# A change to a kernel

A Trainium2 kernel in raw Bass. Each change is traced through the code before it is run; then its result is given, and at the end why.

## The inputs

The reference program's inputs, by name, type and shape:

~~~text
x: float32 [3125, 256]
src: int32 [100000]
dst: int32 [100000]
edge_attr_32: float32 [100000, 32]
edge_type_3: int32 [100000]
L0_gnn_W_layer: float32 [256, 256]
L0_gnn_b_layer: float32 [256]
L0_gnn_w_a1: float32 [1, 256]
L0_gnn_b_a1: float32 [1]
L0_gnn_w_a2: float32 [1, 256]
L0_gnn_b_a2: float32 [1]
L0_ffn_attention_mask: float32 [8, 1, 1, 256]
L0_ffn_wr: float32 [256, 1]
L0_ffn_br: float32 [1]
L0_ffn_w1: float32 [256, 1024]
L0_ffn_b1: float32 [1024]
L0_ffn_w2: float32 [1024, 256]
L0_ffn_b2: float32 [256]
L1_gnn_weights: float32 [3, 3, 256, 256]
L1_gnn_roots: float32 [3, 256, 256]
L1_gnn_biases: float32 [3, 256]
L1_gnn_edge_w: float32 [32, 256]
L1_gnn_edge_b: float32 [256]
L1_ffn_Wr: float32 [256, 8]
L1_ffn_br: float32 [8]
L1_ffn_W1: float32 [8, 256, 512]
L1_ffn_b1: float32 [8, 512]
L1_ffn_W2: float32 [8, 512, 256]
L1_ffn_b2: float32 [8, 256]
L1_ffn_gamma: float32 [256]
L1_ffn_beta: float32 [256]
~~~

## The kernel

This version passes the check below. Parts that the changes do not touch are left out, as marked.

~~~python
import math
from contextlib import ExitStack
import concourse.bass as bass
from concourse import mybir
FP32 = mybir.dt.float32
BF16 = mybir.dt.bfloat16
FP16 = mybir.dt.float16
INT32 = mybir.dt.int32
ALU = mybir.AluOpType
ACT = mybir.ActivationFunctionType
X_AXIS = mybir.AxisListType.X
ds = bass.ds
P = 128
# ... lines 14 to 19 left out
EP, EC = 125, 800
R = 3
# ... lines 22 to 27 left out
BKT_A, BKT_B = NT, R * NT
def slots_tiles(buckets):
    return -(-((E + buckets * (P - 1)) // P) // 8) * 8
TA, TB = slots_tiles(BKT_A), slots_tiles(BKT_B)
QB = TB // 4
TURN = 8
XG = 4
AHEAD = 4
# ... lines 36 to 39 left out
RANKED_BESIDE = RANKED_FIRST + PAIRS // 4
# ... lines 41 to 50 left out
def build(nc, t, out):
    ctx = ExitStack()
    with ctx:
# ... lines 54 to 56 left out
        def S(name):
            if name not in sems:
                sems[name] = ctx.enter_context(nc.semaphore(name))
            return sems[name]
# ... lines 61 to 79 left out
            def did(self, ins):
                ins.then_inc(S(self.name), 1)
                self.n += 1
            def settle(self):
                self.eng.wait_ge(S(self.name), self.n)
            def run(self, ins):
                self.did(ins)
                self.settle()
# ... lines 88 to 98 left out
        acc_mem = sb("acc_mem", [P, (BKT_B + 1) * AC])
        acc = acc_mem.rearrange("p (w c) -> p w c", c=AC)
        sort_mem = sb("sort_mem", [P, 7 * EC])
        keyB = sort_mem[:EP, 0:EC // 2].bitcast(BF16)
        itemB = sort_mem[:EP, EC // 2:5 * EC // 2].rearrange("p (c e) -> p c e", c=2)
        addrB = sort_mem[:, 5 * EC // 2:7 * EC // 2].bitcast(INT32)
        keyA = sort_mem[:EP, 7 * EC // 2:4 * EC].bitcast(BF16)
        dstm, segp, tileA = (sort_mem[:EP, (4 + k) * EC:(5 + k) * EC] for k in range(3))
# ... lines 107 to 113 left out
        iota = sb("iota", [P, P])
        iota_col = sb("iota_col", [P, 1])
        iota_b = sb("iota_b", [P, P], BF16)
        ident = sb("ident", [P, P])
# ... lines 118 to 124 left out
        raw = [acc_mem[:EP, k * EC:(k + 1) * EC].bitcast(INT32) for k in range(5)]
# ... lines 126 to 130 left out
        base_sb = acc_mem[:, o:o + 8 * BKT_B]; o += 8 * BKT_B
        base_r = acc_mem[:, o:o + EC]; o += EC
        base_p = [acc_mem[:, o + k * EC // 2:o + (k + 1) * EC // 2].bitcast(BF16) for k in range(3)]; o += 3 * EC // 2
        loA = acc_mem[:EP, o:o + EC // 2].bitcast(FP16); o += EC // 2
        iotaT = acc_mem[:, o:o + TB]; o += TB
        iota_h = acc_mem[:, o:o + TA // 2].bitcast(FP16); o += TA // 2
        winge = acc_mem[:, o:o + TB]; o += TB
        winbc = acc_mem[:, o:o + TB]; o += TB
        fill = acc_mem[:, o:o + 8 * RW]; o += 8 * RW
        prod = [acc_mem[:EP, o + k * 20 * BKT_A:o + (k + 1) * 20 * BKT_A] for k in range(2)]; o += 40 * BKT_A
        pick = acc_mem[:EP, o:o + 80].bitcast(BF16); o += 80
        slotf = acc_mem[:EP, 0:EC]
        lone = acc_mem[:EP, 0:AHEAD * 256].bitcast(FP16).rearrange("p (h k s) -> p h k s", h=AHEAD, k=4)
        lput = acc_mem[:EP, AHEAD * 256:AHEAD * 768].bitcast(FP16).rearrange("p (h k v s) -> p h k v s", h=AHEAD, k=4, v=2)
        acc_end = (BKT_B + 1) * AC
        EREC = acc_end - 80 * RW - 2 * 640
        assert o <= EREC, o
        erec = acc_mem[:, EREC:EREC + 80 * RW].rearrange("p (h c w) -> p h c w", h=4, c=20)
        attr_in = acc_mem[:EP, EREC + 80 * RW:acc_end].rearrange("p (h c f) -> p h c f", h=2, f=F_ATTR)
        late_mem = [sort_mem[:, 7 * EC // 2 + k * 20 * RW:7 * EC // 2 + (k + 1) * 20 * RW] for k in range(4)]
        late_mem += [z(1650, 20 * RW), sb("late_rec", [P, 20 * RW])]
        late_recs = [m_.rearrange("p (c w) -> p c w", w=RW) for m_ in late_mem]
        held = xnt_mem[:, 0:BKT_A * EC // 2].bitcast(BF16).rearrange("p (b c) -> p b c", b=BKT_A)
        kringL = z(2460, 768, BF16).rearrange("p (k c) -> p k c", k=4)
        prodL = [z(3228 + k * 384, 384)[:EP] for k in range(2)]
        slotgL = z(3996, 20)[:EP]
        slot_i, row_i = (z(4016 + k * 20, 20, INT32)[:EP] for k in range(2))
# ... lines 158 to 163 stand in the diff
        padv = xn_mem[:, 2 * TA + TA // 2 + 4:3 * TA + TA // 2 + 4]
        assert AHEAD * 768 + 4 * TA <= 8 * EC
        tone = [m_.bitcast(FP16).rearrange("p (k t) -> p k t", k=4) for m_ in
                [xn_mem[:EP, h * 2 * TA:(h + 1) * 2 * TA] for h in range(2)] +
                [acc_mem[:EP, AHEAD * 768 + h * 2 * TA:AHEAD * 768 + (h + 1) * 2 * TA] for h in range(2)]]
        o = 4 * TA
        o += TA
        tx = xn_mem[:, o:o + TA]; o += TA
        winA = xn_mem[0:1, o:o + TA].bitcast(INT32); o += TA
        assert o <= NT * D
        htab = xt_mem[:, 0:NT * HC].rearrange("p (t c) -> p t c", c=HC)
        wl = z(32, 2 * D).rearrange("p (k d) -> p k d", k=2)
        xtr = z(544, 2 * D).rearrange("p (h c) -> p h c", h=2)
        dots = z(1056, 5 * D).rearrange("p (t d) -> p t d", d=D)
        tbl = z(32, 2 * TA).rearrange("p (t c) -> p t c", c=2)
        fm = z(4060, 160).rearrange("p (h n) -> p h n", h=2)
        o = 0
        seg1 = xt_mem[:, o:o + 3 * 512].bitcast(BF16).rearrange("p (h k s) -> p h k s", h=3, k=8); o += 3 * 512
        vsel = xt_mem[:, o:o + 1024].rearrange("p (k s) -> p k s", k=8); o += 1024
        segw = xt_mem[:, o:o + 1024].rearrange("p (k s) -> p k s", k=8); o += 1024
        onet = xt_mem[:, o:o + 2 * 1024].rearrange("p (h k s) -> p h k s", h=2, k=8); o += 2 * 1024
# ... lines 185 to 219 left out
        at = x_mem[:, 0:TURN * P].rearrange("p (h n) -> p h n", h=TURN)
# ... lines 221 to 227 left out
        same, weighed, before_ = (winbc[:BKT_B, k * 80:k * 80 + BKT_B] for k in range(3))
        attc = z(768, 256).rearrange("p (h n) -> p h n", h=2)
# ... lines 230 to 247 left out
        at_d = dram("at_d", [P, QB * P])
        x2_d = dram("x2_d", [NP_, D])
        baseB_d, baseA_d = dram("baseB_d", [3, EC * BKT_B], BF16), dram("baseA_d", [3, EC * BKT_A], BF16)
        SORT_B = dict(nb=BKT_B, T=TB, key=keyB, n=0)
        SORT_A = dict(nb=BKT_A, T=TA, key=keyA, n=1)
        GROUPS_A = EC // 20
        BODIES = EC // 20
        def mask_slot(b):
            return held[:EP, b % BKT_A, :]
        def hot_A(q):
            return held[:, :, q * 20:(q + 1) * 20]
        def in_buckets(m_):
            return m_[:EP, :20 * BKT_A].rearrange("p (b c) -> p b c", b=BKT_A)
        def hot_late(g):
            return kringL[:, g % 4, :5 * BKT_B]
        def late_bank(g):
            return bank[4 + g % 2 if g < 4 * RANKED_BESIDE else 7][:EP, :5 * BKT_B]
# ... lines 265 to 267 left out
        def late_step(g):
            return 3 + 3 * (g - 4 * RANKED_BESIDE)
# ... lines 270 to 274 left out
        def _(sp):
            for dst, name in ((src_i, "src"), (dst_i, "dst"), (rel_i, "edge_type_3")):
                sp.dma_start(dst, t[name].rearrange("(p c) -> p c", c=EC)).then_inc(S("ids_loaded"), 16)
            def load_nodes():
# ... lines 279 to 283 left out
                for k, name in enumerate(("L0_gnn_b_layer", "L0_gnn_w_a1", "L0_gnn_w_a2")):
                    sp.dma_start(vecs[:, k, :], t[name].rearrange("(a d) -> a d", a=1).broadcast_to([P, D]))\
                        .then_inc(S("att_w_loaded"), 16)
                for k, name in enumerate(("L0_gnn_b_a1", "L0_gnn_b_a2")):
                    sp.dma_start(small[:, 320 + k:321 + k], t[name].rearrange("(a d) -> a d", a=1).broadcast_to([P, 1]))\
# ... lines 289 to 291 left out
            for q in range(0, TB // 8, 27):
                n = min(27, TB // 8 - q)
                sp.dma_start(rows8[:, q:q + n, :], fill.rearrange("p (a c) -> p a c", a=1).broadcast_to([P, n, 8 * RW]))\
# ... lines 295 to 301 left out
            def load_rows(i):
                for h in range(2):
                    if i:
                        sp.wait_ge(S("rankedB"), 4 * i + 2 * h - 2)
                    rows = baseB_d[:, (2 * i + h) * 10 * BKT_B:(2 * i + h + 1) * 10 * BKT_B].rearrange("s (k c) -> s k c", k=2)
                    sp.dma_start(kringL[EP:, 2 * h:2 * h + 2, :5 * BKT_B], rows).then_inc(S(f"row{h}"), 16)
# ... lines 308 to 322 left out
            sp.dma_start(be_f, t["L1_gnn_edge_b"].rearrange("(a d) -> a d", a=1).broadcast_to([P, D]))\
# ... lines 324 to 329 left out
            def feed(l, Q):
                h = Q % TURN
                if Q >= TURN:
# ... lines 333 to 336 left out
                    sp.wait_ge(S("seg_ready"), l * QB + Q - TURN + 1)
                elif l:
                    sp.wait_ge(S("attr_packed"), QB)
                    for x_ in range(XG):
                        sp.wait_ge(S(f"landed{x_}"), landed_before(l, x_))
                    sp.wait_ge(S("seg_ready"), l * QB)
                sp.dma_start(rec[h].rearrange("p k w -> p (k w)"),
                             recs[:, Q * 4 * RW:(Q + 1) * 4 * RW]).then_inc(S(f"fed{h}"), 16)
            def store_at(Q):
                sp.wait_ge(S("attr_ready"), Q + 1)
                sp.dma_start(at_d[:, Q * P:(Q + 1) * P], at[:, Q % TURN, :]).then_inc(S(f"at_moved{Q % TURN}"), 16)
            def load_at(l, Q):
# ... lines 349 to 351 left out
                sp.wait_ge(S("projected"), l * QB + max(0, Q - TURN + 1))
                sp.dma_start(at[:, h, :], at_d[:, Q * P:(Q + 1) * P]).then_inc(S(f"at_moved{h}"), 16)
# ... lines 354 to 394 left out
            sp.dma_start(vecs[:, 0:LAYERS, :], t["L1_gnn_biases"].rearrange("(a l) d -> a l d", a=1).broadcast_to([P, LAYERS, D]))\
                .then_inc(S("layer_w_loaded"), 16)
            for l in range(LAYERS):
                lag = LAG if l == 0 else 0
                for Q in range(TURN, QB + lag):
                    if Q < QB:
# ... lines 401 to 405 left out
                    for i in range(NT):
                        if Q == min(READY[i] + TURN - 2, QB - 1):
# ... lines 408 to 410 left out
                if l < LAYERS - 1:
# ... lines 412 to 414 left out
                    for i in range(NT):
                        if READY[i] + TURN + 8 >= QB + lag:
# ... lines 417 to 420 left out
            for k, name in ((2, "L1_ffn_gamma"), (3, "L1_ffn_beta")):
                sp.dma_start(vecs[:, k, :], t[name].rearrange("(a d) -> a d", a=1).broadcast_to([P, D]))\
                    .then_inc(S("norm_w_loaded"), 16)
            sp.wait_ge(S("chosen"), 1)
            for c in range(2):
# ... lines 426 to 432 left out
                sp.dma_start(vecs[:, c, :], t["L1_ffn_b2"][ds(e, 1), :].broadcast_to([P, D])).then_inc(S("moe_w_loaded"), 16)
# ... lines 434 to 445 left out
        def _(pool):
# ... lines 447 to 453 left out
            g.iota(fill.bitcast(INT32).rearrange("p (t c) -> p t c", c=RW)[:, :, W_SRC:W_SRC + 1], pattern=[[1, 8], [0, 1]],
                   base=0, channel_multiplier=24).then_inc(S("p_const"), 1)
            g.iota(iota, pattern=[[1, P]], base=0, channel_multiplier=0,
                   allow_small_or_imprecise_dtypes=True).then_inc(S("p_const"), 1)
            g.iota(iota_b, pattern=[[1, P]], base=0, channel_multiplier=0,
                   allow_small_or_imprecise_dtypes=True).then_inc(S("p_const"), 1)
            g.iota(iota_col, pattern=[[1, 1]], base=0, channel_multiplier=1,
# ... lines 461 to 464 left out
            g.iota(iotaT, pattern=[[1, TB]], base=0, channel_multiplier=0,
                   allow_small_or_imprecise_dtypes=True).then_inc(S("p_const"), 1)
            g.memset(zeros, 0.0).then_inc(S("p_const"), 1)
            g.iota(addrB, pattern=[[1, EC]], base=P * TB - EP * EC, channel_multiplier=EC).then_inc(S("p_const"), 1)
            g.memset(erec, 0.0).then_inc(S("p_const"), 1)
            for late in late_recs:
                g.memset(late, 0.0).then_inc(S("p_const"), 1)
# ... lines 472 to 497 left out
            for l in range(LAYERS):
# ... lines 499 to 507 left out
                def gather_x(i, quads=TURN):
                    for h in range(quads):
                        Q = TURN * i + h
                        pool.wait_ge(S(f"fed{h}"), fed_before(l, h) + i * 16 + 16)
                        if due(2 * Q - 2 * XG + 2):
                            pool.wait_ge(S("multiplied"), l * 2 * QB + 2 * Q - 2 * XG + 2)
# ... lines 514 to 522 left out
        def _(act):
# ... lines 524 to 528 left out
            def store_base_B():
                act.wait_ge(S("base_ready"), 1)
                for k in range(3):
                    act.dma_start(baseB_d[k, :].rearrange("(k j b) -> j k b", j=100, b=BKT_B),
                                  base_p[k][:100, :8 * BKT_B].rearrange("j (k b) -> j k b", b=BKT_B)).then_inc(S("base_stored"), 16)
            def store_base_A():
# ... lines 535 to 539 left out
                act.dma_start(held[EP:, :, :].rearrange("p b c -> p (b c)"), baseA_d).then_inc(S("held_rows"), 16)
            def make_records(i):
# ... lines 542 to 544 left out
                rec_ = record_slot(i)[:EP]
                a.activation(rec_[:, :, 0:F_ATTR], attr_in[:, i % 2, :, :], ACT.Copy).then_inc(S("attr_hi"), 1)
                a.activation(rec_[:, :, W_SRC].bitcast(INT32), itemB[:, 0, i * 20:(i + 1) * 20].bitcast(INT32), ACT.Copy)\
                    .then_inc(S("attr_hi"), 1)
                a.activation(rec_[:, :, W_SEG], itemB[:, 1, i * 20:(i + 1) * 20], ACT.Copy).then_inc(S("attr_hi"), 1)
# ... lines 550 to 559 left out
            def put_values(Q, h):
# ... lines 561 to 563 left out
                for k in range(4):
                    c = slice(4 * Q + k, 4 * Q + k + 1)
                    a.activation(lput[:, h, k, 0, :], lone[:, h, k, :], ACT.Copy, scale=dstm[:, c]).then_inc(S("values_put"), 1)
                    a.activation(lput[:, h, k, 1, :], lone[:, h, k, :], ACT.Copy, scale=segp[:, c]).then_inc(S("values_put"), 1)
# ... lines 568 to 572 left out
            def select(o):
                for k in range(8):
# ... lines 575 to 579 left out
                    a.activation(vsel[:, k, :], seg1[:, o % 3, k, :], ACT.Copy, scale=pay[:, o % 4, k, HC - 1:HC])\
                        .then_inc(S("v_ready"), 1)
            def weigh(o):
                act.wait_ge(S("weight_ready"), o + 1)
                for k in range(8):
                    if o:
                        act.wait_ge(S("att_summed"), 8 * (o - 1) + k + 1)
                    a.activation(segw[:, k, :], seg1[:, o % 3, k, :], ACT.Copy, scale=fm[:, o % 2, 64 + k:65 + k])\
                        .then_inc(S("weighted"), 1)
            def keep_turned(o):
# ... lines 590 to 592 left out
                a.activation(onet[:, o % 2, :, :].rearrange("p k s -> p (k s)"), turned_ps, ACT.Copy).then_inc(S("onet_ready"), 1)
# ... lines 594 to 609 left out
            def turn_all(n, lo=0, hi=NT):
                for tt in range(lo, hi):
                    act.wait_ge(S("xn_all"), n * NT + tt + 1)
                    a.activation(xt[:, :, tt * P:(tt + 1) * P], bank[tt % 2][:, :D].rearrange("p (k n) -> p k n", k=2), ACT.Copy)\
# ... lines 614 to 632 left out
            act.dma_start(vecs[:, 0, :], t["wr_mod"].rearrange("(a d) -> a d", a=1).broadcast_to([P, D]))\
                .then_inc(S("mod_v_loaded"), 16)
            act.dma_start(vecs[:, 1, :], t["L0_ffn_b2"].rearrange("(a d) -> a d", a=1).broadcast_to([P, D]))\
                .then_inc(S("mod_v_loaded"), 16)
            act.dma_start(br_sb, t["L0_ffn_br"].rearrange("(a d) -> a d", a=1).broadcast_to([P, 1]))\
                .then_inc(S("mod_v_loaded"), 16)
            sqrt_of_var(2)
            turn_all(0)
            act.wait_ge(S("mod_w_loaded"), 48)
            hidden(0, ACT.Gelu_apprx_tanh)
            sqrt_of_var(3)
            def clear_windows(w, n):
                a.activation(acc_mem[:, w * AC:(w + n) * AC], zero.broadcast_to([P, n * AC]), ACT.Copy)\
                    .then_inc(S("acc_cleared"), 1)
            act.wait_ge(S("x2_ready"), 1)
            for u in range(4):
                act.wait_ge(S(f"edges_put{u}"), BODIES // 4 * 320)
            for i in range(NT):
                clear_windows(R * i, R)
            clear_windows(BKT_B, 1)
            act.wait_ge(S("x2_moved"), 80)
            act.wait_ge(S("state_ready"), 5)
            for l in range(LAYERS):
                def copy_attr(Q, h, n):
                    act.wait_ge(S("rec_turned"), Q + 1)
                    if due(Q - TURN + 1):
# ... lines 659 to 665 stand in the diff
                        act.wait_ge(S("rec_turned"), Q - 1)
                    a.activation(attc[:, h % 2, :].rearrange("p (k f) -> p k f", k=4), rec[h][:, :, 0:F_ATTR], ACT.Copy)\
                        .then_inc(S("attr_packed"), 1)
                def relu(Q, h):
                    for j in range(2):
                        act.wait_ge(S("multiplied"), l * 2 * QB + 2 * Q + j + 1)
                        mm = msg[:, h % 2, 2 * j:2 * j + 2, :D]
                        a.activation(mm, mm, ACT.Relu).then_inc(S("msg_ready"), 1)
                def flatten(i):
                    n = l * NT + i
                    act.wait_ge(S("flushed_b"), l * TB + min(TB, 4 * READY[i]))
                    if l == 0:
                        act.wait_ge(S("inv_ready"), i + 1)
                    if n:
                        act.wait_ge(S("flat_turned"), 2 * n)
                    for r in range(R):
                        last = a.activation(flat[:, r, :], acc[:, R * i + r, :D], ACT.Copy,
                                            scale=inv[:, R * i + r:R * i + r + 1])
                    last.then_inc(S("flat_ready"), 1)
                def keep_flat_turned(i, b):
                    n = l * NT + i
                    act.wait_ge(S("flat_turned"), 2 * n + b + 1)
                    if n:
                        act.wait_ge(S("applied"), n)
                    a.activation(turned[:, b * 512:(b + 1) * 512], bank[7], ACT.Copy).then_inc(S("turn_copied"), 1)
# ... lines 691 to 695 left out
                for Q in range(QB + 6):
                    if Q < QB:
                        relu(Q, Q % TURN)
                    if l == 0 and Q + 4 < QB:
                        copy_attr(Q + 4, (Q + 4) % TURN, (Q + 4) // TURN)
                    if l == 0 and Q + 5 < QB:
# ... lines 702 to 726 left out
        def _(pe):
            m = nc.tensor
            pe.wait_ge(S("p_const"), FILL_MADE)
            def count(s):
                nb, n_ = s["nb"], s["n"]
                before = n_ * BKT_B
# ... lines 733 to 751 left out
                if n_ == 0:
                    pe.wait_ge(S("basecol_ready"), 1)
                    for k in range(8):
                        last = m.transpose(bank[3][:100, k * nb:(k + 1) * nb] if k * nb + nb <= 512 else
                                           bank[4][:100, (k * nb - 450):(k * nb - 450) + nb],
                                           cum[:nb, k * 100:(k + 1) * 100], ident[:nb, :nb])
# ... lines 758 to 767 left out
            def rank_late(g):
# ... lines 769 to 774 left out
                m.matmul(late_bank(g), tri_b[:, :EP], hot_late(g), start=True, stop=True).then_inc(S("rankedB"), 1)
# ... lines 776 to 785 left out
            for q in range(GROUPS_A):
                if q >= 2:
                    pe.wait_ge(S("rank_masked"), q - 1)
                m.matmul(in_buckets(bank[q % 2]), tri_b[:, :EP], hot_A(q), start=True, stop=True).then_inc(S("ranked"), 1)
# ... lines 790 to 793 left out
            def turn_xn(tt):
                if due(tt - 1):
                    pe.wait_ge(S("xn_turn_copied"), tt - 1)
                for k in range(2):
                    last = m.transpose(bank[4 + 3 * (tt % 2)][:, k * P:(k + 1) * P], xn[:, tt, k * P:(k + 1) * P], ident)
# ... lines 799 to 813 left out
            m.transpose(bank[7][0:1, 0:P], gmin[:, 0:1], ident).then_inc(S("head_pe"), 1)
# ... lines 815 to 817 left out
            m.transpose(bank[7][:BKT_A, 0:P], a1, ident).then_inc(S("head_pe"), 1)
# ... lines 819 to 838 left out
            def turn_v(o, j):
# ... lines 840 to 842 left out
                for k in range(4):
                    last = m.transpose(bank[j][:, k * P:(k + 1) * P], vsel[:, 4 * j + k, :], ident)
                last.then_inc(S("v_turned"), 1)
            def turn_onehot(o):
# ... lines 847 to 849 left out
                for k in range(8):
                    last = m.transpose(turned_ps[:, k * P:(k + 1) * P], seg1[:, o % 3, k, :], ident_b)
# ... lines 852 to 868 left out
            for s_ in range(OCTS + 3):
# ... lines 870 to 887 left out
                for g in range(4 * RANKED_BESIDE, 4 * BODIES):
                    if s_ == late_step(g):
                        rank_late(g)
            def turn_all(n, ready, rows):
                for tt in range(NT):
# ... lines 893 to 895 left out
                    for k in range(2):
                        last = m.transpose(bank[tt % 2][:, k * P:(k + 1) * P], rows[:, tt, k * P:(k + 1) * P], ident)
# ... lines 898 to 924 left out
                        for j in range(8):
                            last = m.matmul(bank[4 + q][:, :D], hid_sb[:, h, j, q * P:(q + 1) * P], w2_sb[:, j, :],
                                            start=(j == 0), stop=(j == 7))
                        last.then_inc(S("tok_done"), 1)
                pe.wait_ge(S("xt_copied"), n * NT + NT)
                up(0, 512)
                up(1, 512)
                down(0, 0, 512)
                with pe.Fori(1, 3) as i:
                    up(2 * i, 512)
                    down(2 * i - 1, 1, 512)
                    up(2 * i + 1, 512)
                    down(2 * i, 0, 512)
                up(6, NP_ - 6 * 512)
                down(5, 1, 512)
                down(6, 0, NP_ - 6 * 512)
            turn_all(0, "xn2_ready", xn)
            pe.wait_ge(S("mod_w_loaded"), 48)
            two_products(0, choose=count_reached)
            for l in range(LAYERS):
                if l == 0:
# ... lines 946 to 955 stand in the diff
                        pe.wait_ge(S("attr_ready"), Q + 1)
                    else:
                        pe.wait_ge(S(f"at_moved{h}"), kept_before(l, h) + Q // TURN * 16 + 16)
                    if l or Q:
                        pe.wait_ge(S("multiplied"), l * 2 * QB + 2 * Q)
                    for k in range(4):
                        rows = slice(32 * k, 32 * k + 32)
                        m.matmul(proj[:, k, :D], one16[rows, :], wb[rows, :], start=True, stop=False)
                    for k in range(4):
                        rows = slice(32 * k, 32 * k + 32)
                        last = m.matmul(proj[:, k, :D], at[rows, h, :], we[rows, :], start=False, stop=True)
                    last.then_inc(S("projected"), 1)
                def sums(Q):
                    pe.wait_ge(S("seg_ready"), l * QB + Q + 1)
                    for k in range(4):
                        tile = 4 * Q + k
                        if k % 2 == 0:
                            pe.wait_ge(S("msg_ready"), l * 2 * QB + 2 * Q + k // 2 + 1)
                        if l or tile >= 2:
                            pe.wait_ge(S("flushed_b"), l * TB + max(0, tile - 1))
                        m.matmul(bank[5 + tile % 2][:, :AC], oneh[:, Q % 2, k, :], msg[:, Q % 2, k, :], start=True, stop=True)\
# ... lines 977 to 980 left out
                def turn_window(i, b):
# ... lines 982 to 990 left out
                    for r in (2 * b, 2 * b + 1):
                        rows = flat[:, r, :] if r < R else xw[:, i % 2, :]
                        for c in range(2):
                            last = m.transpose(bank[7][:, (2 * (r % 2) + c) * P:(2 * (r % 2) + c + 1) * P], rows[:, c * P:(c + 1) * P], ident)
# ... lines 995 to 1004 left out
                for Q in range(QB + 7):
                    if Q + 1 < QB:
                        project(Q + 1)
                    if Q < QB:
                        sums(Q)
                    if l == 0 and Q + 4 < QB:
# ... lines 1011 to 1015 left out
                            turn_window(i, 1)
                        if Q == step_of(i, 6):
                            apply(i)
            for tt in range(NT):
                pe.wait_ge(S("xn4_ready"), tt // 5 + 1)
                for k in range(2):
                    last = m.matmul(bank[4 + k][:, 0:1], x_sb[:, tt, k * P:(k + 1) * P], ones[:, 0:1],
                                    start=(tt == 0), stop=(tt == NT - 1))
            last.then_inc(S("rows_summed"), 1)
            pe.wait_ge(S("gate_w_loaded"), 32)
            pe.wait_ge(S("mean_ready"), 1)
            for k in range(2):
                last = m.matmul(bank[6][0:1, 0:NE], small[:, 490 + k:491 + k], wr_sb[:, k, :], start=(k == 0), stop=(k == 1))
            last.then_inc(S("logits_made"), 1)
            turn_all(1, "xn4_ready", x_sb)
            pe.wait_ge(S("top_ready"), 1)
            m.matmul(bank[5][:, 0:2], ones[0:1, :], gate[0:1, 56:58], start=True, stop=True).then_inc(S("top_spread"), 1)
            pe.wait_ge(S("moe_w_loaded"), 128)
            pe.wait_ge(S("moe_w_scaled"), 1)
            two_products(1)
        @block.vector
        def _(dve):
# ... lines 1038 to 1043 stand in the diff
            v.tensor_scalar(tri_b[:EP, :], iota[:EP, :], iota_col[:EP], None, ALU.is_gt).then_inc(S("const_ready"), 1)
            dve.wait_ge(S("ids_loaded"), 48)
            st.did(v.tensor_single_scalar(hi_i, dst_i, 7, ALU.logical_shift_right))
            st.did(v.tensor_single_scalar(lo_i, dst_i, 127, ALU.bitwise_and))
            st.settle()
            st.run(v.scalar_tensor_tensor(keyB, hi_i, float(R), rel_i, ALU.mult, ALU.add))
            def make_items():
                st.did(v.tensor_copy(itemB[:, 0, :].bitcast(INT32), src_i))
                st.run(v.tensor_copy(itemB[:, 1, :], lo_i))
                dve.sem_inc(S("items_ready"), 1)
            def split_ids():
                dve.wait_ge(S("p_const"), ALL_MADE)
                st.did(v.tensor_single_scalar(hi_i, src_i, 7, ALU.logical_shift_right))
                st.did(v.tensor_single_scalar(lo_i, src_i, 127, ALU.bitwise_and))
                st.did(v.tensor_scalar(dstm, dst_i, float(-MID), None, ALU.add))
                st.settle()
                st.did(v.tensor_copy(keyA, hi_i))
                st.did(v.tensor_scalar(segp, lo_i, 1.0, None, ALU.add))
                st.did(v.tensor_copy(iota_h, iotaT[:, :TA]))
                st.settle()
            def count(s):
                nb, n_, T = s["nb"], s["n"], s["T"]
                before = n_ * BKT_B
# ... lines 1067 to 1075 left out
                if n_ == 0:
# ... lines 1077 to 1082 left out
                    st.run(v.tensor_scalar(same, iota[:nb, :nb], col(12), None, ALU.is_ge))
                    st.run(v.scalar_tensor_tensor(same, iota[:nb, :nb], col(13), same, ALU.is_lt, ALU.mult))
# ... lines 1085 to 1095 left out
                if n_ == 0:
# ... lines 1097 to 1100 left out
                    st.run(v.scalar_tensor_tensor(before_, bank[5][:nb, 64:64 + nb], float(P), iota[:nb, :nb], ALU.mult, ALU.add))
# ... lines 1102 to 1129 left out
                if n_ == 0:
                    st.run(v.tensor_copy(col(15), bank[2][:nb, 2:3]))
                    st.run(v.tensor_scalar(small[:nb, 16:16 + NT], iota[:nb, :NT], float(R), col(15), ALU.mult, ALU.is_equal))
# ... lines 1133 to 1145 left out
                    for k, (step, first) in enumerate(((1.0, 0.0), (float(D), 0.0), (2.0, 0.0))):
                        st.run(v.tensor_scalar(ordp.rearrange("a (i k) -> a i k", k=4)[:, :, k], bank[7][0:1, 0:NT], step, first,
                                               ALU.mult, ALU.add))
            def product_A(q):
                dve.wait_ge(S("ranked"), q + 1)
                if q >= 2:
                    dve.wait_ge(S("rank_summed"), q - 1)
                v.tensor_tensor(in_buckets(prod[q % 2]), in_buckets(bank[q % 2]), hot_A(q)[:EP], ALU.mult)\
                    .then_inc(S("rank_masked"), 1)
            def slots_A(q):
                dve.wait_ge(S("rank_masked"), q + 1)
                v.tensor_reduce(slotf[:, q * 20:(q + 1) * 20], in_buckets(prod[q % 2]).rearrange("p b c -> p c b"),
                                X_AXIS, ALU.add).then_inc(S("rank_summed"), 1)
            def split_slots():
                dve.wait_ge(S("rank_summed"), GROUPS_A)
                st.run(v.tensor_copy(hi_i, slotf))
                st.run(v.tensor_single_scalar(lo_i, hi_i, 127, ALU.bitwise_and))
                st.run(v.tensor_single_scalar(hi_i, hi_i, 7, ALU.logical_shift_right))
                st.did(v.tensor_copy(loA, lo_i))
                st.run(v.tensor_copy(tileA, hi_i))
            def late_onehot(g):
# ... lines 1167 to 1173 stand in the diff
            def late_product(g):
                dve.wait_ge(S("rankedB"), g + 1)
                if g >= 2:
                    dve.wait_ge(S("dve_step"), slots_step[g - 2])
                v.tensor_tensor(prodL[g % 2][:, :5 * BKT_B], late_bank(g), hot_late(g)[:EP], ALU.mult).then_inc(S("maskedB"), 1)
            def late_slots(g):
                dve.wait_ge(S("maskedB"), g + 1)
                st.did(v.tensor_reduce(slotgL[:, g % 4 * 5:g % 4 * 5 + 5],
                                       prodL[g % 2][:, :5 * BKT_B].rearrange("p (c b) -> p c b", b=BKT_B), X_AXIS, ALU.add))
                slots_step[g] = st.n
            def late_address(i):
                st.settle()
                st.run(v.tensor_copy(slot_i, slotgL))
                st.did(v.tensor_single_scalar(row_i, slot_i, 127, ALU.bitwise_and))
                st.run(v.tensor_single_scalar(slot_i, slot_i, 7, ALU.logical_shift_right))
                v.scalar_tensor_tensor(addrB[:EP, i * 20:(i + 1) * 20], row_i, float(TB), slot_i, ALU.mult, ALU.add)\
                    .then_inc(S("addr_ready"), 1)
            def late_group(g):
                late_product(g)
                late_slots(g)
                if g % 4 == 3:
                    late_address(g // 4)
# ... lines 1196 to 1259 left out
            for c, dst in ((1, a1), (2, a2)):
                for t0 in range(0, NT, 5):
                    vb = vecs[:, c:c + 1, :].broadcast_to([P, 5, D])
                    st.run(v.tensor_tensor(dots, htab[:, t0:t0 + 5, :D], vb, ALU.mult))
                    st.run(v.tensor_reduce(dst[:, t0:t0 + 5], dots, X_AXIS, ALU.add))
            st.did(v.tensor_scalar(a1, a1, small[:, 320:321], None, ALU.add))
            st.run(v.tensor_scalar(a2, a2, small[:, 321:322], None, ALU.add))
            st.run(v.tensor_reduce(gmin[:, 0:1], a2, X_AXIS, ALU.min, negate=True))
            dve.sem_inc(S("head_step"), 1)
            dve.wait_ge(S("head_pe"), 1)
            st.run(v.tensor_reduce(gmin[0:1, 1:2], bank[7][0:1, 0:P], X_AXIS, ALU.max))
            dve.sem_inc(S("head_step"), 1)
            dve.wait_ge(S("head_pe"), 2)
            st.run(v.tensor_copy(gmin[:, 1:2], bank[7][:, 256:257]))
            st.did(v.tensor_scalar(a1, a1, gmin[:, 1:2], None, ALU.subtract))
            st.run(v.tensor_scalar(htab[:, :, D + 1], a2, gmin[:, 1:2], None, ALU.add))
            dve.sem_inc(S("htab_ready"), 1)
            dve.wait_ge(S("head_pe"), 3)
            st.run(v.tensor_copy(a1t[:BKT_A, :], bank[7][:BKT_A, 0:P]))
            dve.sem_inc(S("head_step"), 1)
            dve.wait_ge(S("head_pe"), 4)
            st.did(v.tensor_scalar(winA, winbc[0:1, :TA], float(AC), None, ALU.mult))
            st.did(v.memset(tx[:, 0:1], 0.0))
            st.did(v.tensor_tensor(tx[:, 1:], winbc[:, 1:TA], winbc[:, :TA - 1], ALU.is_equal))
            st.run(v.tensor_scalar(fm[:, 0, 0:1], iota_col, 12.0, None, ALU.mult))
            late_body(7)
# ... lines 1286 to 1292 stand in the diff
                    v.tensor_scalar(tone[h][:, k, :], iota_h[:EP], tileA[:, 4 * Q + k:4 * Q + k + 1], None, ALU.is_equal)\
                        .then_inc(S("tiles_hot"), 1)
            for p in range(PAIRS):
                g = 4 * RANKED_FIRST + p
                late_onehot(g)
                hot_columns(2 * p, 2 * p % AHEAD)
                if p >= 2:
                    late_product(g - 2)
                hot_columns(2 * p + 1, (2 * p + 1) % AHEAD)
                if p >= 2:
                    late_slots(g - 2)
                    if (g - 2) % 4 == 3:
                        late_address((g - 2) // 4)
            for g in range(4 * RANKED_FIRST + PAIRS - 2, 4 * RANKED_FIRST + PAIRS):
                late_group(g)
            dve.wait_ge(S("column_put"), EC)
            dve.wait_ge(S("h_stored"), 16)
            halves = [(512 * b, min(512, TA - 512 * b)) for b in range(2)]
            for b, (lo_, n) in enumerate(halves):
                st.did(v.tensor_scalar(recS[:, lo_:lo_ + n], bank[2 + b][:, :n], -1.0, None, ALU.add))
            st.settle()
            st.run(v.tensor_scalar(padv, recS, -1.0, fm[:, 0, 0:1], ALU.is_equal, ALU.mult))
            for b, (lo_, n) in enumerate(halves):
                v.scalar_tensor_tensor(recI[:, lo_:lo_ + n], bank[b][:, :n], float(MID), padv[:, lo_:lo_ + n],
                                       ALU.add, ALU.add).then_inc(S("recI_ready"), 1)
            for b, (lo_, n) in enumerate(halves):
                st.did(v.tensor_copy(tbl[:, lo_:lo_ + n, 0], bank[6 + b][:, :n]))
            st.did(v.memset(acc_mem[:, :(BKT_A + 1) * AC], 0.0))
            st.settle()
# ... lines 1322 to 1328 stand in the diff
                dve.wait_ge(S("v_turned"), 2 * o + j + 1)
                v.tensor_reduce(fm[:, o % 2, 4 * j:4 * j + 4], bank[j].rearrange("p (k e) -> p k e", k=4), X_AXIS, ALU.max)\
                    .then_inc(S("v_maxed"), 1)
            def running_max(o):
                h, t8 = o % 2, slice(8 * o, 8 * o + 8)
                run_at = fm[:, h, 16:24]
                vm, run = (fm[:, h, c:c + 8] for c in (0, 8))
                new = tbl[:, t8, 1]
                dve.wait_ge(S("v_maxed"), 2 * o + 2)
                st.run(v.tensor_tensor_scan(run, tx[:, t8], vm, 0.0 if o == 0 else fm[:, 1 - h, 15:16], ALU.mult, ALU.max))
                st.run(v.tensor_tensor(run_at, run, tbl[:, t8, 0], ALU.add))
                v.scalar_tensor_tensor(new, run_at, 0.01, run_at, ALU.mult, ALU.max).then_inc(S("tbl_ready"), 1)
            def rescale(o):
                h = o % 2
                gap = fm[:, h, 56:64]
                dve.wait_ge(S("tbl_ready"), o + 1)
                if o:
                    st.run(v.tensor_tensor(gap, tbl[:, 8 * o - 1:8 * o + 7, 1], tbl[:, 8 * o:8 * o + 8, 1], ALU.subtract))
                else:
                    st.did(v.memset(gap[:, 0:1], 0.0))
                    st.run(v.tensor_tensor(gap[:, 1:], tbl[:, 0:7, 1], tbl[:, 1:8, 1], ALU.subtract))
# ... lines 1350 to 1373 left out
            for s_ in range(OCTS + 3):
                turns_, sums_ = 0 <= s_ - 1 < OCTS, 0 <= s_ - 2 < OCTS
                late = [g for g in range(4 * RANKED_BESIDE, 4 * BODIES) if s_ in (late_step(g), late_step(g) + 1)]
                if s_ >= 3:
                    wins = offsets_A(2 * (s_ - 3) + 1)
                    flush_A(s_ - 3, 4, wins)
                    flush_A(s_ - 3, 5, wins)
                if turns_:
                    maxima(s_ - 1, 0)
                if s_ >= 3:
                    flush_A(s_ - 3, 6, wins)
                if turns_:
                    maxima(s_ - 1, 1)
                if s_ >= 3:
                    flush_A(s_ - 3, 7, wins)
                if turns_:
                    running_max(s_ - 1)
                if sums_:
                    wins = offsets_A(2 * (s_ - 2))
                    flush_A(s_ - 2, 0, wins)
                if turns_:
                    rescale(s_ - 1)
                if sums_:
                    flush_A(s_ - 2, 1, wins)
                if s_ < OCTS:
                    one_hots(s_)
                if turns_:
                    logit_sum(s_ - 1)
                if sums_:
                    flush_A(s_ - 2, 2, wins)
                if turns_:
                    logit_leak(s_ - 1)
                    logit_less(s_ - 1)
                for g in late:
                    if s_ == late_step(g):
                        late_onehot(g)
                    else:
                        late_group(g)
                if sums_:
                    flush_A(s_ - 2, 3, wins)
            def offsets(Q):
                return nc.values_load_multi_w_load_instructions(
                    winB[0:1, 4 * Q:4 * Q + 4], [mybir.EngineType.DVE], min_val=0, max_val=BKT_B * AC,
                    skip_runtime_bounds_check_because="the windows are clamped to the spare one as they are packed")[1]
            def flush(Q, k, wins, bank_, summed, flushed, off):
                if due(Q * 4 + k):
                    dve.wait_ge(flushed, off + Q * 4 + k)
                if k % 2 == 0:
                    dve.wait_ge(summed, off + Q * 4 + k + 2)
                a_ = acc_mem[:, ds(wins[k], AC)]
# ... lines 1424 to 1441 left out
            for t0 in range(0, NT, 5):
                st.run(v.tensor_tensor(tok_dots, xn[:, t0:t0 + 5, :], vecs[:, 0:1, :].broadcast_to([P, 5, D]), ALU.mult))
# ... lines 1444 to 1462 left out
            def largest_reached(key, first):
                st.run(v.memset(prefix, 0.0))
                for n, unit in enumerate((4096.0, 256.0, 16.0, 1.0)):
                    st.run(v.tensor_scalar(bounds, iota[:, 1:16], unit, prefix, ALU.mult, ALU.add))
                    st.run(v.tensor_tensor(at_least, key.rearrange("p (a t) -> p a t", a=1).broadcast_to([P, 15, NT]),
                                           bounds.rearrange("p (d a) -> p d a", a=1).broadcast_to([P, 15, NT]), ALU.is_ge))
# ... lines 1469 to 1502 left out
            st.run(v.tensor_copy(row, iota_col))
            st.run(v.tensor_single_scalar(row, row, 31, ALU.bitwise_and))
            st.run(v.tensor_copy(small[:, 1:2], row))
            for c in range(3):
                st.run(v.tensor_scalar(small[:, 2 + c:3 + c], small[:, 1:2], float(c), None, ALU.is_equal))
            st.run(v.tensor_scalar(wb, wb, small[:, 2:3], None, ALU.mult))
            for c in range(2):
                st.run(v.scalar_tensor_tensor(wb, be_p[c], small[:, 3 + c:4 + c], wb, ALU.mult, ALU.add))
            st.run(v.memset(zero, 0.0))
            dve.sem_inc(S("edge_w_ready"), 1)
            for tt in range(NT):
                cf = coef[:, tt:tt + 1]
                y = token_tile(0, tt)
                st.run(v.scalar_tensor_tensor(y, y, cf, xn[:, tt, :], ALU.mult, ALU.add))
                st.run(v.tensor_tensor(x_sb[:, tt, :], x_sb[:, tt, :], y, ALU.add))
                if tt % 5 == 4:
                    dve.sem_inc(S("x2_group"), 1)
                norm_stats(x_sb, tt)
            st.settle()
            dve.sem_inc(S("x2_ready"), 1)
            layer_norm(3, xn, "state_ready", stats_made=True, group=5, order=NORM_ORDER)
# ... lines 1524 to 1540 stand in the diff
                    v.tensor_tensor(oneh[:, Q % 2, :, :], column_numbers.rearrange("p (a s) -> p a s", a=1).broadcast_to([P, 4, P]),
                                    rec[h][:, :, W_SEG:W_SEG + 1].broadcast_to([P, 4, P]), ALU.is_equal)\
                        .then_inc(S("seg_ready"), 1)
                def multiply(Q, j):
                    h = Q % XG
                    if j == 0:
                        dve.wait_ge(S(f"landed{h}"), landed_before(l, h) + Q // XG * 64 + 64)
                        if Q > 1:
                            dve.wait_ge(S("summed"), l * TB + 4 * Q - 4)
                        dve.wait_ge(S("projected"), l * QB + Q + 1)
                    v.tensor_tensor(msg[:, Q % 2, 2 * j:2 * j + 2, :D], proj[:, 2 * j:2 * j + 2, :D],
                                    xg[h][:, 2 * j:2 * j + 2, :], ALU.mult).then_inc(S("multiplied"), 1)
                def keep_counts(i):
                    dve.wait_ge(S("flushed_b"), l * TB + min(TB, 4 * READY[i]))
                    three = inv[:, R * i:R * i + R]
                    st.run(v.tensor_scalar(three, acc[:, R * i:R * i + R, D], 1.0, None, ALU.max))
                    st.run(v.reciprocal(three, three))
                    dve.sem_inc(S("inv_ready"), 1)
                def update(i):
                    n, h = l * NT + i, i % 2
                    dve.wait_ge(S("applied"), n + 1)
                    if n:
# ... lines 1563 to 1582 left out
                for Q in range(QB + 9):
                    if Q < QB:
                        multiply(Q, 0)
                        multiply(Q, 1)
                    if 0 < Q <= QB:
# ... lines 1588 to 1590 left out
                    if Q < QB:
                        compare(Q)
                    if 0 < Q <= QB:
# ... lines 1594 to 1613 left out
            row8 = iota[0:1, 0:8]
# ... lines 1615 to 1663 left out
            def scaled(t0):
                xx = x_sb[:, t0:t0 + 5, :]
                st.run(v.tensor_tensor(xx, xx, vecs[:, 2:3, :].broadcast_to([P, 5, D]), ALU.mult))
# ... lines 1667 to 1693 left out
~~~

## The check

Each version is built for the chip and then run in the instruction-level simulator with its race detector on. The run must end, and the outputs must be finite and agree with the reference within bounds. A version can fail by a data race, a semaphore race, a deadlock, NaN or inf, wrong values, a read of memory that it has not written, or a refusal by the build. The simulator fills memory that was never written with NaN and refuses most reads of bytes that still belong to an earlier tile. The race detector takes semaphore waits and drains, with what follows from them, as order. Queue order serves between TensorE's matmuls and transposes, except in the row-tile case below; on another engine it does not order a compute instruction's write after an earlier compute instruction's read, whatever the distance. It also counts as data races, when nothing orders them, two engines on one PSUM bank and 32-partition quadrant, reads included; two matmuls from different row tiles of one tiling mode into one bank and quadrant; and two Pool instructions in which different Q7 cores both read or both write the same 16 partitions, the cores being counted from each operand's start partition. A wait on an engine's compute instruction covers its earlier compute instructions. Most reads of SBUF or PSUM bytes last written under another tensor's name are refused, padding included.

## Change 1, to the kernel above

~~~diff
--- before.py
+++ after.py
@@ -158,6 +158,7 @@
         banks = ctx.enter_context(nc.psum_tensor("banks", [P, 8 * 512], FP32))[:]
         bank = [banks[:, 512 * k:512 * (k + 1)] for k in range(8)]
         turned_ps = bank[2].bitcast(BF16)
+        numbers, column_numbers = (bank[k][:, 3 * P:4 * P] for k in (7, 4))
         proj = banks[:, 0:2048].rearrange("p (k n) -> p k n", k=4)
         recI = xn_mem[:, 0:TA].bitcast(INT32)
         recS = xn_mem[:, TA:TA + TA // 2].bitcast(BF16)
@@ -659,7 +660,7 @@
                         act.wait_ge(S("projected"), Q - TURN + 1)
                     if due(n * 16):
                         act.wait_ge(S(f"at_moved{h}"), n * 16)
-                    a.activation(at[:, h, :], bank[4][:, h % 4 * P:(h % 4 + 1) * P], ACT.Copy).then_inc(S("attr_ready"), 1)
+                    a.activation(at[:, h, :], bank[4][:, Q % 3 * P:(Q % 3 + 1) * P], ACT.Copy).then_inc(S("attr_ready"), 1)
                 def pack_attr(Q, h, n):
                     act.wait_ge(S(f"fed{h}"), fed_before(l, h) + n * 16 + 16)
                     if due(Q - 1):
@@ -946,10 +947,10 @@
                     pe.wait_ge(S("edge_w_ready"), 1)
                     pe.wait_ge(S("tok_added"), NT)
                 def turn(Q):
-                    if Q >= 4:
-                        pe.wait_ge(S("attr_ready"), Q - 3)
+                    if Q >= 3:
+                        pe.wait_ge(S("attr_ready"), Q - 2)
                     pe.wait_ge(S("attr_packed"), Q + 1)
-                    m.transpose(bank[4][:, Q % 4 * P:(Q % 4 + 1) * P], attc[:, Q % 2, :], ident).then_inc(S("rec_turned"), 1)
+                    m.transpose(bank[4][:, Q % 3 * P:(Q % 3 + 1) * P], attc[:, Q % 2, :], ident).then_inc(S("rec_turned"), 1)
                 def project(Q):
                     h = Q % TURN
                     if l == 0:
@@ -1038,6 +1039,7 @@
             v = nc.vector
             st = Steps(dve, "dve_step")
             dve.wait_ge(S("p_const"), GRID_MADE - 2)
+            st.did(v.tensor_copy(numbers, iota))
             st.did(v.tensor_scalar(ident, iota, iota_col, None, ALU.is_equal))
             st.did(v.tensor_scalar(ident_b, iota, iota_col, None, ALU.is_equal))
             st.did(v.tensor_scalar(tri, iota, iota_col, None, ALU.is_gt))
@@ -1167,7 +1169,7 @@
                 if g >= 4:
                     dve.wait_ge(S("maskedB"), g - 3)
                 kr = hot_late(g)[:EP].rearrange("p (c b) -> p c b", b=BKT_B)
-                io = iota_b[:EP, 0:BKT_B].rearrange("p (a b) -> p a b", a=1).broadcast_to([EP, 5, BKT_B])
+                io = numbers[:EP, 0:BKT_B].rearrange("p (a b) -> p a b", a=1).broadcast_to([EP, 5, BKT_B])
                 ky = keyB[:, g * 5:g * 5 + 5].rearrange("p (c a) -> p c a", a=1).broadcast_to([EP, 5, BKT_B])
                 v.tensor_tensor(kr, io, ky, ALU.is_equal).then_inc(S("onehot2"), 1)
             slots_step = {}
@@ -1286,7 +1288,7 @@
             def hot_columns(Q, h):
                 if Q >= AHEAD:
                     dve.wait_ge(S("column_put"), 4 * (Q - AHEAD) + 4)
-                v.tensor_tensor(lone[:, h, :, :], iota_b[:EP].rearrange("p (a s) -> p a s", a=1).broadcast_to([EP, 4, P]),
+                v.tensor_tensor(lone[:, h, :, :], numbers[:EP].rearrange("p (a s) -> p a s", a=1).broadcast_to([EP, 4, P]),
                                 loA[:, 4 * Q:4 * Q + 4].rearrange("p (c a) -> p c a", a=1).broadcast_to([EP, 4, P]),
                                 ALU.is_equal).then_inc(S("lo_ready"), 1)
                 for k in range(4):
@@ -1322,7 +1324,7 @@
             def one_hots(o):
                 if o >= 3:
                     dve.wait_ge(S("weighted"), 8 * (o - 2))
-                v.tensor_tensor(seg1[:, o % 3, :, :], iota_b.rearrange("p (a s) -> p a s", a=1).broadcast_to([P, 8, P]),
+                v.tensor_tensor(seg1[:, o % 3, :, :], numbers.rearrange("p (a s) -> p a s", a=1).broadcast_to([P, 8, P]),
                                 recS[:, 8 * o:8 * o + 8].rearrange("p (c a) -> p c a", a=1).broadcast_to([P, 8, P]),
                                 ALU.is_equal).then_inc(S("oneh_ready"), 1)
             def maxima(o, j):
@@ -1524,17 +1526,14 @@
             for u in range(4):
                 dve.wait_ge(S(f"edges_put{u}"), BODIES // 4 * 320)
             st.did(v.memset(msg[:, :, :, D:AC], 1.0))
+            st.did(v.tensor_copy(column_numbers, iota))
             for k in range(4):
                 st.run(v.tensor_scalar(winB4[:, :, k], winpB, 7 * k, 127, ALU.logical_shift_right, ALU.bitwise_and))
             st.run(v.tensor_scalar(winB, winB, float(AC), None, ALU.mult))
             for l in range(LAYERS):
                 dve.wait_ge(S("acc_cleared"), NT + 1 + l * NT)
-                if l == 1:
-                    dve.wait_ge(S("attr_ready"), QB)
-                    st.run(v.tensor_copy(bank[4][:, :P], iota))
                 def flush_B(Q, k, wins):
                     flush(Q, k, wins, bank[5 + k % 2], S("summed"), S("flushed_b"), l * TB)
-                column_numbers = bank[4][:, :P] if l else iota
                 def compare(Q):
                     h = Q % TURN
                     dve.wait_ge(S(f"fed{h}"), fed_before(l, h) + Q // TURN * 16 + 16)
~~~

### Trace

1. The hunks, in order.
 - Allocation: `numbers` is bank 7 columns 384..511; `column_numbers` is bank 4 columns 384..511.
 - ACT `copy_attr`: the slot in bank 4 goes from `h % 4` to `Q % 3`.
 - PE `turn`: slot `Q % 3`, and the wait becomes `attr_ready` >= Q-2 from Q = 3.
 - DVE start: `tensor_copy(numbers, iota)`.
 - `late_onehot`, `hot_columns`, `one_hots`: the input `iota_b` (SBUF) becomes `numbers` (PSUM bank 7).
 - Layers: `column_numbers` is copied once, before the `l` loop. The layer 1 copy and its `attr_ready` >= QB wait go, and `compare` reads bank 4 in layer 0 too.

2. Sizes. `EP*EC` is 100000. In `count`, `k * nb - 450` begins bank 4 at k = 6, which gives `BKT_B` = 75 and `NT` = 25. `slots_tiles` gives TA = ceil8(103175 // 128 = 806) = 808 and TB = ceil8(855) = 856, so QB = 214. Bank columns 384..511 lie inside 512, and three 128-column slots fill 0..383. No bytes overlap between slots and numbers.

3. Operand legality. `numbers` is fp32 and is written by VectorE with a 4-byte dtype. Each changed `tensor_tensor` has one PSUM input, the other (`keyB`, `loA`, `recS`, `rec`) being in SBUF. The Trainium skill's PSUM page allows VectorE one PSUM tensor input, so these are legal. The integers 0..127 compare exactly.

4. The `Q % 3` rotation. `turn(3)` reuses slot 0 and waits for `attr_ready` >= 1, which is `copy_attr(0)`. `turn(100)` reuses slot 1 of Q = 97 and waits for 98. `turn(213)` waits for 211, which is `copy_attr(210)`. Reader and writer agree. Could the tighter wait hang? `copy_attr(Q)` needs only `rec_turned` Q+1, `projected` Q-7 and its store, none of them ahead of `turn(Q)`, so the printed waits form no cycle.

5. First write of `numbers`. It follows the `p_const` wait that also serves `ident`, which reads the same `iota`. Later `st.settle()` calls, for one before `keyB` is made, cover it before any one-hot reads it. The bytes exist under the name `banks`.

6. Do other printed users of bank 7 overwrite columns 384..511 before the last `one_hots`? `late_bank` spans 5*75 = 375 columns. `turn_xn` and the printed head transposes end by column 257. The `tbl` read of bank 7 covers 808-512 = 296. The elided matmuls cannot be checked. `turn_window` covers the whole bank, but only in the layers, after the last use.

7. Does bank 7 collide in the s_ loop? PE `rank_late(g)` writes bank 7 at s_ = 3, 6, and so on, while DVE `one_hots` reads it. At s_ = 3 DVE runs `one_hots(3)`, then `late_onehot`, which raises `onehot2`. The wait of `rank_late` on that is left out, but the matmul consumes the data. At s_ = 4 DVE first passes `maxima(3, 0)`, which waits for `v_turned` >= 7; if PE's `turn_v(3)` comes in its trip 4, after `rank_late`, the pair is ordered. Placement lies in left-out lines. With OCTS = TA/8 = 101 the last `one_hots` is at s_ = 100. This place yields no proven fault. Before the loop, `turn_xn` and the head use bank 7 near `late_body` calls that are left out, so nothing can be settled there either.

8. Layer 0, the moved read. DVE `compare(Q)` now reads `bank[4][:, 384:512]` on all 128 partitions. In that layer PE runs `m.transpose(bank[4][:, Q % 3 * P:...` and ACT runs `a.activation(at[:, h, :], bank[4][:, Q % 3 * P:...`. The PSUM page says that two engines on one bank and quadrant at once collide whatever the columns, reads included, so disjoint slots do not help. Before the change layer 0 used `iota`, and bank 4 was read by DVE only after `attr_ready` >= QB. The question is whether the remaining waits keep the three engines apart.

9. ACT against DVE. In ACT trip Q the order is `relu(Q)`, then `copy_attr(Q + 4)`. At Q = 10, `relu(10)` waits for `multiplied` >= 22, and `copy_attr(14)` waits for `rec_turned` >= 15, `projected` >= 7 and a store. On DVE, `compare(11)` waits for `fed3`, and `multiply(11, 0)` ahead of it waits for `landed3`, `summed` >= 40 and `projected` >= 12. `projected` 12 is `project(11)`, which waits for `attr_ready` >= 12, so it implies `copy_attr(11)`. Nothing there waits for `copy_attr(14)`, whose `attr_ready` value is 15.

10. The other direction: does `copy_attr(14)` wait for `compare(11)`? It needs `turn(14)`. PE trip 10 runs `project(11)`, `sums(10)`, then the block guarded by `Q + 4 < QB`, whose body is left out. `sums(10)` waits for `seg_ready` >= 11, which is `compare(10)`, not `compare(11)`. If that block holds `turn(Q + 4)`, as its guard indicates, `compare(10)` is ordered before `turn(14)` and `compare(11)` is not.

11. PE against DVE for the same pair. `turn(14)` waits for `attr_ready` >= 12 and `attr_packed` >= 15. `compare(11)` follows `project(11)`, which PE issues before `turn(14)` in the same trip. The flushes between the multiplies and `compare(11)`, for Q = 10, wait for `summed` of `sums(10)`, also before `turn(14)`. So `turn(14)` and `compare(11)` are free to meet in bank 4. At Q = 0, `turn(4)` and `compare(1)` stand the same way. The last pair, `turn(213)` and `compare(210)`, does too.

12. The new copy `v.tensor_copy(column_numbers, iota)`. It follows `dve.sem_inc(S("edge_w_ready"), 1)` and the `edges_put` waits. PE's gate into layer 0 is `edge_w_ready` and `tok_added`; neither follows this copy. `turn(0)` then needs `attr_packed` >= 1, and `pack_attr` waits for `fed`. No printed wait in that chain names `dve_step` for this copy, so the first turns may also write bank 4 beside it.

13. Layer 1. Without the `attr_ready` >= QB wait the first `compare` has no explicit wait on the layer 0 transposes, but `acc_cleared` at 2*NT+1 comes late on ACT; this matters little beside steps 9 to 11.

14. Forecast. Values, slots and legality hold. The ranks in bank 7 appear arranged around the readers. In bank 4, `compare` in layer 0 shares bank and quadrants with `turn` on PE and `copy_attr` on ACT, with no order between trip Q+1's compare and trip Q's turn. The race detector should report this PSUM bank conflict, or an earlier one in bank 7 among the left-out lines; both are of the same kind.

Verdict before the run: it fails with a data race (chance of passing: 4 in 100).

### Result

The version failed with a data race.

~~~text
PsumBankConflict: PSUM bank conflict (core 0): PE WRITE(banks) and the earlier DVE WRITE(banks) both use PSUM bank 4, partitions 0-31, and nothing orders them: the earlier instruction is DVE instruction #4345 and engine PE is only synchronized with DVE instructions through #4343.
Prior Instruction I-66187 : DVE TensorCopy out=[dt.float32@banks_set+2432:[[4096, 128], [1, 128]]] in=[dt.float32@iota_set:[[128, 128], [1, 128]]]  update:S[dve_step]++1
Current Instruction I-36156 :  PE Matmult wait:S[attr_packed]>=1 out=[dt.float32@banks_set+2048:[[4096, 128], [1, 128]]] in=[dt.float32@ident_set:[[128, 128], [1, 128]], dt.float32@z_mem_set+768:[[5500, 128], [1, 128]]] start_tensor_calc=True stop_tensor_calc=True is_transpose=True tile_size=(128, 128) tile_position=(0, 0)  update:S[rec_turned]++1
~~~

## Trying a fix

Step 12 found this: DVE #4345 is the `column_numbers` copy, while PE, ordered only through #4343, writes bank 4 in `turn(0)`. Copying before `x2_ready` orders it through ACT's `pack_attr`. Steps 9 to 11 show the same slip for `compare`; waits on `attr_ready` and `seg_ready` must alternate both sides.

~~~diff
--- before.py
+++ after.py
@@ -950,4 +950,6 @@
                     if Q >= 3:
                         pe.wait_ge(S("attr_ready"), Q - 2)
+                    if Q >= 4:
+                        pe.wait_ge(S("seg_ready"), Q - 3)
                     pe.wait_ge(S("attr_packed"), Q + 1)
                     m.transpose(bank[4][:, Q % 3 * P:(Q % 3 + 1) * P], attc[:, Q % 2, :], ident).then_inc(S("rec_turned"), 1)
@@ -1521,4 +1523,5 @@
                     dve.sem_inc(S("x2_group"), 1)
                 norm_stats(x_sb, tt)
+            st.did(v.tensor_copy(column_numbers, iota))
             st.settle()
             dve.sem_inc(S("x2_ready"), 1)
@@ -1527,5 +1530,4 @@
                 dve.wait_ge(S(f"edges_put{u}"), BODIES // 4 * 320)
             st.did(v.memset(msg[:, :, :, D:AC], 1.0))
-            st.did(v.tensor_copy(column_numbers, iota))
             for k in range(4):
                 st.run(v.tensor_scalar(winB4[:, :, k], winpB, 7 * k, 127, ALU.logical_shift_right, ALU.bitwise_and))
@@ -1537,4 +1539,6 @@
                 def compare(Q):
                     h = Q % TURN
+                    if l == 0:
+                        dve.wait_ge(S("attr_ready"), min(QB, Q + 4))
                     dve.wait_ge(S(f"fed{h}"), fed_before(l, h) + Q // TURN * 16 + 16)
                     v.tensor_tensor(oneh[:, Q % 2, :, :], column_numbers.rearrange("p (a s) -> p a s", a=1).broadcast_to([P, 4, P]),
~~~

The copy settles before `x2_ready`, which ACT awaits before packing, so `turn(0)` follows it. `compare(Q)` then follows `copy_attr(Q + 3)`, and `turn(Q + 4)` follows `compare(Q)`, so bank 4 changes hands in order. The new waits add a cycle only if left-out lines place turns or stores later than their guards suggest. An overwrite of `numbers` in bank 7 by a left-out matmul could still show as wrong values. Passing is more likely than not. Chance of passing: 76 in 100.

The patched version passed the check.

The pass confirms that the order now suffices in bank 4, and no bank 7 conflict showed; the patched version was not run on a chip. It cures the fault and keeps both sets of numbers in PSUM. It gives up the overlap of `compare(Q)` with `turn(Q + 3)` and `copy_attr(Q + 3)`, the pair of steps 9 to 11. The try says that waits on both sides "must alternate"; if `turn(Q + 4)` is called after `sums(Q)`, as its guard indicates, the wait in `sums` on `seg_ready` >= Q+1 already orders it after `compare(Q)`, and the new `seg_ready` wait adds no order. No run tested the moved copy or either new wait alone, and the need for the new waits rests on the left-out call of `turn`.

## Why change 1 failed

The rule comes from the check and the PSUM page of the Trainium skill: two engines on one bank and quadrant need an order between them, whatever the columns.

In the kernel before the change, layer 0 compares against `iota` in SBUF. Bank 4 gets the numbers only at `l == 1`, after `attr_ready` >= QB, when every transpose has been copied out.

By the PSUM page, a chip raises `PSUM_COLLISION` when the two overlap in time, and colliding writes are mostly dropped. Whether this one copy overlaps depends on timing (not run); the order is truly missing.

The trace in hindsight. Step 12 named the reported pair, as a possibility: "the first turns may also write bank 4 beside it". Step 14 is false in saying "The race detector should report this PSUM bank conflict", meaning `compare` against `turn` and `copy_attr`, or one in bank 7: the run stopped at the copy against `turn(0)`. Steps 8 to 11 describe a second fault, likely real but not run alone; they rest on the left-out call of `turn`, and the patched version adds waits for it. Step 14's "The ranks in bank 7 appear arranged around the readers" agrees with the last run: the patched version changed nothing in bank 7 and passed. Steps 6 and 7 could not settle this from the printed lines.

To carry over. When a constant moves into spare columns of a PSUM bank that another engine uses, check the order of its one-time write as well as of every read, by bank and quadrant: a semaphore raised before the write does not cover it.
